# A change to a kernel

A Trainium2 kernel in raw Bass. Each change is traced through the code before it is run; then its result is given, and at the end why.

## The inputs

The reference program's inputs, by name, type and shape:

~~~text
x: float32 [16, 100, 512]
ctx_2048: float32 [16, 361, 512]
mask_BxS2_bk0: bool [16, 361]
g_xattn: float32 [1]
g_ffn: float32 [1]
L0_xattn_norm_w: float32 [512]
L0_xattn_wq: float32 [512, 512]
L0_xattn_wk: float32 [512, 512]
L0_xattn_wv: float32 [512, 512]
L0_xattn_wo: float32 [512, 512]
L0_xattn_wg: float32 [512, 512]
L0_ffn_gate_up_packed: int32 [2816, 64]
L0_ffn_gate_up_scales: float16 [4, 2816]
L0_ffn_down_packed: int32 [512, 176]
L0_ffn_down_scales: float16 [11, 512]
~~~

## The kernel

This version passes the check below. Parts that the changes do not touch are left out, as marked.

~~~python
from contextlib import ExitStack
import numpy as np
import concourse.bass as bass
from concourse import mybir
F32, F32R, BF16, F16 = mybir.dt.float32, mybir.dt.float32r, mybir.dt.bfloat16, mybir.dt.float16
I32, I16, U8 = mybir.dt.int32, mybir.dt.int16, mybir.dt.uint8
ALU = mybir.AluOpType
ACT = mybir.ActivationFunctionType
AXIS_X = mybir.AxisListType.X
B, L, D = 16, 100, 512
M = 361
HEADS, HD = 16, 32
KT = D // 128
NB = 4
GROUPS = B // NB
GT = NB * L
HG = 4
HPG = HEADS // HG
# ... lines 19 to 22 left out
STEPS = HEADS
# ... lines 24 to 38 left out
KINDS = "uduudu"
PIECES = len(KINDS) * (GROUPS - 1)
UP_PIECES, DOWN_PIECES = KINDS.count("u") * (GROUPS - 1), KINDS.count("d") * (GROUPS - 1)
LEFT = [sum(1 if k == "u" else 2 for k in KINDS[:q]) for q in range(len(KINDS) + 1)]
LN_EPS, RMS_EPS = 1e-5, 1e-6
def build(nc, x, ctx_tail, ctx_full, mask, mask_tail, g_xattn, g_ffn, norm_w, wq, wk, wv, wo, wg,
          packed, gu_scales, dn_scales, identity, shifts, x1_dram, gu_dram, dn_dram, out):
    es = ExitStack()
    with es:
# ... lines 48 to 75 left out
        xn = sb(phase_a, "xn", [L, NB, D], F32)
# ... lines 77 to 98 left out
        oT = [sb(phase_a, f"oT_{half}", [128, HG, GT], F32R) for half in ("hi", "lo")]
        gate = [sb(phase_a, f"gate{b}", [L, D], F32) for b in range(NB)]
# ... lines 101 to 104 left out
        left = [sb(phase_a, f"left{s}", [128, 2 * D], F32R) for s in range(2)]
# ... lines 106 to 110 left out
        part = [[[sb(phase_b, f"part{s}_{i}{h}", [128, TG], F32) for h in range(2)] for i in ("gate", "up")] for s in range(2)]
# ... lines 112 to 117 left out
        ssq = sb(phase_b, "ssq", [128, 2], F32)
        ms = sb(phase_b, "ms", [128, 2], F32)
        rrms = sb(phase_b, "rrms", [128, 2], F32)
# ... lines 121 to 127 stand in the diff
        s_mask = sem("mask_loaded")
        s_normw = sem("norm_w_loaded")
        s_gates = sem("gate_scalars_loaded")
        s_w = {name: sem(f"{name}_loaded") for name in ("wq", "wk", "wv", "wg", "wo")}
        s_x = [sem(f"x_loaded{b}") for b in range(NB)]
        s_x1st = [sem(f"x1_stored{b}") for b in range(NB)]
# ... lines 134 to 146 left out
        s_pj, s_pjhi, s_pjlo = sem("projected"), sem("projection_hi"), sem("projection_lo")
        s_g, s_o = sem("gate_projected"), sem("out_projected")
        s_sc, s_max, s_exp = sem("scores_ready"), sem("max_ready"), sem("exp_done")
        s_pt, s_pthi, s_ptlo = sem("probsT_ready"), sem("probsT_hi"), sem("probsT_lo")
        s_pv, s_inv, s_on = sem("attn_ready"), sem("inverse_ready"), sem("attn_normed")
        s_gate, s_gated, s_x1 = sem("gate_ready"), sem("gated_ready"), sem("x1_ready")
# ... lines 153 to 165 left out
        s_dec, s_left, s_kept = sem("piece_decoded"), sem("piece_left"), [sem(f"piece_kept{s}") for s in range(2)]
# ... lines 167 to 172 left out
        s_gu, s_ea, s_ed = sem("gate_up_ready"), sem("group_scaled_act"), sem("group_scaled_dve")
# ... lines 174 to 176 left out
        s_out = [sem(f"out_stored{s}") for s in range(2)]
        block = es.enter_context(nc.Block())
        HI, LO = 0, 1
# ... lines 180 to 187 stand in the diff
            return slice(first % RING, first % RING + count)
        def chunks_beside(j, t):
            chunks = [(n, c) for n in TILES_BESIDE[j] for c in range(FT)]
# ... lines 191 to 200 left out
        def product(out_ap, lhs, rhs, tiles):
            last = None
            for t in range(tiles):
                for p, (a, b) in enumerate(PASSES):
# ... lines 205 to 250 stand in the diff
            return [(g, i)] if not isinstance(g, int) or g < GROUPS else []
        def scores_at(g, i):
            if i % HPG != SCORES_AT:
                return []
            g, hg = (g, i // HPG + 1) if i // HPG + 1 < HG else (g + 1, 0)
            return [(g, hg)] if not isinstance(g, int) or g < GROUPS else []
        def last_step(g, i):
            return (g, i - 1) if i else (g - 1, STEPS - 1)
        def value_cols(name, vh, rows, blk):
            c, half = int(name[1]), "AB".index(name[0])
            cols = slice(HPG * 2 * VW * half, HPG * 2 * VW * (half + 1))
# ... lines 262 to 265 left out
        FULL_JOBS = [f"V{c}" for c in range(CHUNKS)] + ["X"] + [f"{k}{hg}" for hg in range(HG) for k in "KQT"]
        def full_count(b, name):
            return len(FULL_JOBS) * b + FULL_JOBS.index(name) + 1
        SETUP = 8
        FJ, FO = bank[0], bank[1]
        @block.sync
        def _(sp):
            sp.dma_start(gates[:, 0:1], g_xattn.unsqueeze(0).broadcast_to([128, 1])).then_inc(s_gates, 16)
            sp.dma_start(gates[:, 1:2], g_ffn.unsqueeze(0).broadcast_to([128, 1])).then_inc(s_gates, 16)
            for b in range(NB):
                sp.dma_start(xn[:, b, :], x[b]).then_inc(s_x[b], 16)
# ... lines 277 to 279 left out
            def load_tail_mask(g):
                sp.dma_start(mraw[:, :], mask_tail[bass.ds(g, 1), :].broadcast_to([128, KC])).then_inc(s_mraw, 16)
# ... lines 282 to 288 left out
            load_weight("wg", wg)
            load_weight("wo", wo)
            sp.dma_start(shift[:, :], shifts).then_inc(s_shift, 16)
# ... lines 292 to 314 stand in the diff
            def load_scales(g, q):
# ... lines 316 to 336 stand in the diff
                load_piece(g, 1)
                load_scales(g, KINDS.index("d"))
            def load_gate_up(tiles):
                for t in tiles:
                    sp.dma_start(wgu[t][:, :, :].rearrange("p k c -> p (k c)").bitcast(F32), gu_dram[t]).then_inc(s_wgu[t], 16)
            def load_down():
                for c in range(FT):
                    for half in range(2):
                        sp.dma_start(wdn[c][half][:, :].bitcast(F32), dn_dram[2 * (c // 2) + half, :, D * (c % 2):D * (c % 2) + D]).then_inc(s_wdn, 16)
            def all_kept():
                for s in range(2):
                    sp.wait_ge(s_kept[s], 16 * (1 + LEFT[-1] // 2 * (GROUPS - 1)))
            x1_flat = x1_dram.rearrange("b t d -> (b t) d")
            out_flat = out.rearrange("b t d -> (b t) d")
            def load_x1(j):
                sp.dma_start(xb[:, 0:2, :], x1_flat[bass.ds(TG * j, 256), :].rearrange("(m p) d -> p m d", p=128)).then_inc(s_xb, 16)
                sp.dma_start(xb[0:64, 2, :], x1_flat[bass.ds(TG * j + 256, 64), :]).then_inc(s_xb, 16)
            def full_loads(b):
                sp.dma_start(ctx_raw[:, :, 0:M], ctx_full[bass.ds(b, 1)].rearrange("o k p c -> p (o k) c")).then_inc(f_load, 16)
                sp.dma_start(xa[:, 0, :], x[bass.ds(b, 1)].rearrange("o t d -> (o t) d")).then_inc(f_load, 16)
                sp.dma_start(mraw[:, 0:M], mask[bass.ds(b, 1), :].broadcast_to([128, M])).then_inc(f_load, 16)
            def full_store(b):
# ... lines 359 to 364 stand in the diff
                sp.wait_ge(s_pjlo, len(HEAD))
                sp.wait_ge(s_mb, 1)
                full_loads(0)
                with sp.Fori(0, B - 1) as b:
                    full_store(b)
                    full_loads(b + 1)
# ... lines 371 to 378 stand in the diff
                load_x1(0)
                load_down()
            with sp.Else():
                for b in range(NB):
                    sp.sem_inc(s_x1st[b], 16)
                for b in range(2):
# ... lines 385 to 401 stand in the diff
                load_gate_up((5, 6))
                sp.wait_ge(s_pj, split_count(GROUPS - 1, "B2"))
                load_gate_up((0, 1, 2, 3, 4))
                sp.wait_ge(s_pj, split_count(GROUPS - 1, "K3"))
                load_gate_up((7, 8, 9, 10))
                sp.wait_ge(s_g, NB * GROUPS)
                for b in range(NB):
# ... lines 409 to 415 stand in the diff
            def load_residual_tile(n):
                if n >= 2:
                    sp.wait_ge(s_yo, n - 1)
# ... lines 419 to 439 left out
        def _(pool):
            nc.gpsimd.memset(halfpow[:, :], -0.5).then_inc(s_pconst, 1)
            nc.gpsimd.memset(ones[:, :], 1.0).then_inc(s_pconst, 1)
            def mask_bias(g):
                wait_apart(pool, s_mraw, 16 * (g + 1))
                if not isinstance(g, int) or g:
                    wait_apart(pool, s_sc, STEPS * g)
# ... lines 447 to 451 left out
            def layer_pow(g, b):
                pool.wait_ge(s_ln, 3 * (NB * g + b) + 3)
                nc.gpsimd.tensor_tensor(rstd[0:L, b:b + 1], var[0:L, b:b + 1], halfpow[0:L, b:b + 1], ALU.pow)\
                  .then_inc(s_pow, 1)
# ... lines 456 to 464 stand in the diff
                        mask_bias(g + 1)
            def weight_lo(name, k):
                pool.wait_ge(s_whole[name], k + 1)
# ... lines 468 to 471 left out
            for b in range(NB):
                layer_pow(0, b)
            nc.gpsimd.memset(vb[LO][:, :, :, :].bitcast(F32), 0.0).then_inc(s_vones, 1)
            for n, (c, first, count, blk) in enumerate((c, *seg) for c in range(CHUNKS) for seg in SEGMENTS[c]):
                wait_apart(pool, s_vones, n + 2)
                nc.gpsimd.memset(vb[HI][first:first + count, c, blk, :].rearrange("p (h w) -> p h w", w=VW)[:, :, HD:HD + 1].bitcast(F32),
# ... lines 478 to 495 left out
            with pool.Else():
                for i in range(LOOP_FROM):
                    step(0, i)
                with pool.Fori(0, GROUPS - 1) as g:
                    for i in range(LOOP_FROM, STEPS):
                        step(g, i)
                    for i in range(LOOP_FROM):
                        step(g + 1, i)
                for i in range(LOOP_FROM, STEPS):
                    step(GROUPS - 1, i, True)
# ... lines 506 to 526 left out
            for j in range(FGROUPS):
                for t in range(FT):
# ... lines 529 to 535 left out
                    elif j:
# ... lines 537 to 544 left out
        def _(act):
# ... lines 546 to 553 left out
            def ctx_hi(g, k):
                if k == 0:
                    act.wait_ge(s_ctx, 16 * (g + 1))
                    if not isinstance(g, int) or g:
                        act.wait_ge(s_pj, split_count(g - 1, "K3"))
                nc.scalar.activation(ctxT[HI][:, k, :], ctx_raw[:, k, :], ACT.Copy).then_inc(s_ctxhi, 1)
            def job_hi(c, name):
# ... lines 561 to 569 stand in the diff
                if name[0] in "AB":
                    for first, count, blk in SEGMENTS[n]:
                        rows = slice(first, first + count)
                        last = nc.scalar.activation(value_cols(name, HI, rows, blk),
                                                    src[rows, 0:HALF].rearrange("p (h d) -> p h d", d=HD), ACT.Copy)
                elif name[0] == "X":
                    last = nc.scalar.activation(xT[HI][:, :, L * n:L * n + L],
                                                src[:, 0:KT * L].rearrange("p (k t) -> p k t", k=KT), ACT.Copy)
                elif name[0] == "Q":
                    last = nc.scalar.activation(qT[HI][:, :], src[:, 0:GT], ACT.Copy, scale=HD ** -0.5)
                elif name[0] == "K":
# ... lines 581 to 584 left out
            def exp_step(g, i):
                n = STEPS * g + i
                act.wait_ge(s_max, n + 1)
                if not isinstance(n, int) or n >= 2:
                    act.wait_ge(s_pt, n - 1)
                for b in range(NB):
                    cols = slice(TAIL * b, TAIL * b + TAIL)
                    last = nc.scalar.activation(probs[i % 2][:, cols], SC[i % HPG][0:L, cols], ACT.Exp, bias=nmax[:, i % 4, b:b + 1])
                last.then_inc(s_exp, 1)
            def probsT_hi(g, i):
                n = STEPS * g + i
                act.wait_ge(s_pt, n + 1)
                if not isinstance(n, int) or n >= 2:
                    act.wait_ge(s_pv, n - 1)
                nc.scalar.activation(pT[i % 2][HI][:, :, :].rearrange("k c t -> k (c t)"), PT[:, 0:CHUNKS * L],
                                     ACT.Copy).then_inc(s_pthi, 1)
            def step(g, i, last=False):
                probsT_hi(g, i)
                for ahead in step_ahead(g, i):
                    exp_step(*ahead)
                for job in beside(g, i):
                    if job[1][0] != "O":
                        job_hi(*job)
                if last and i in TURNED_AT:
                    mT_hi(0, TURNED_AT[i])
                if not last:
                    for k in CTX_AT.get(i, ()):
                        ctx_hi(g + 1, k)
# ... lines 613 to 633 left out
            def mT_hi(j, m):
                act.wait_ge(s_mt, 3 * j + m + 1)
                rows = ROWS[m]
                nc.scalar.activation(mT[j % 2][HI][:, :, 128 * m:128 * m + rows],
                                     TURNED[:, 0:KT * rows].rearrange("p (k t) -> p k t", k=KT), ACT.Copy).then_inc(s_mthi, 1)
# ... lines 639 to 653 left out
            with act.If(wants_full(act)):
                act.wait_ge(s_vones, 2)
                job_hi(0, "A0")
                act.wait_ge(s_pjlo, len(HEAD))
                with act.Fori(0, B) as b:
# ... lines 659 to 664 left out
                    for hg in range(HG):
                        full_hi(b, f"K{hg}")
                        full_hi(b, f"Q{hg}")
                        for h in range(HPG):
                            n = HEADS * b + HPG * hg + h
                            act.wait_ge(f_max, n + 1)
                            nc.scalar.activation(probs[0][:, :], SC[h][0:L, 0:KC], ACT.Exp, bias=nmax[:, h, 0:1]).then_inc(f_exp, 1)
# ... lines 672 to 676 left out
                    nc.scalar.activation(gate[0][:, :], FJ[0:L, :], ACT.Tanh, scale=0.5).then_inc(f_gate, 1)
# ... lines 678 to 745 left out
        def _(dve):
# ... lines 747 to 755 left out
            def job_lo(c, name):
                n = int(name[1])
                dve.wait_ge(s_pjhi, split_count(c, name))
# ... lines 759 to 770 left out
                elif name[0] == "K":
# ... lines 772 to 775 left out
            def layer_stats(g, b):
                c = 3 * (NB * g + b)
                dve.wait_ge(s_x[b], 16 * (g + 1))
                nc.vector.bn_stats(stats[0:L, b, :], xn[:, b, :]).then_inc(s_ln, 1)
                wait_apart(dve, s_ln, c + 1)
                nc.vector.bn_aggr(mv[0:L, b, :], stats[0:L, b, :]).then_inc(s_ln, 1)
                dve.wait_ge(s_ln, c + 2)
                nc.vector.tensor_scalar(var[0:L, b:b + 1], mv[0:L, b, 1:2], 1.0 + RMS_EPS, LN_EPS * RMS_EPS, ALU.mult, ALU.add)\
                  .then_inc(s_ln, 1)
            def normalise(g, b):
                dve.wait_ge(s_pow, NB * g + b + 1)
                nc.vector.tensor_scalar(xn[:, b, :], xn[:, b, :], mv[0:L, b, 0:1], rstd[0:L, b:b + 1], ALU.subtract, ALU.mult)\
                  .then_inc(s_xn, 1)
            def row_max(g, i):
                dve.wait_ge(s_sc, STEPS * g + i + 1)
                nc.vector.tensor_reduce(nmax[:, i % 4, :], SC[i % HPG][0:L, 0:KC].rearrange("t (b k) -> t b k", b=NB),
                                        AXIS_X, ALU.max, negate=True).then_inc(s_max, 1)
            def probsT_lo(g, i):
                dve.wait_ge(s_pthi, STEPS * g + i + 1)
                nc.vector.tensor_tensor(pT[i % 2][LO][:, :, :].rearrange("k c t -> k (c t)"), PT[:, 0:CHUNKS * L],
                                        pT[i % 2][HI][:, :, :].rearrange("k c t -> k (c t)").bitcast(F32), ALU.subtract)\
                  .then_inc(s_ptlo, 1)
            def attn_norm(g, i):
                n, hg, h = STEPS * g + i, i // HPG, i % HPG
                pv = PV[0:L, 0:NB * VW].rearrange("t (b w) -> t b w", w=VW)
# ... lines 801 to 803 left out
                nc.vector.tensor_tensor(o[hg % 2][:, :, HD * h:HD * h + HD], pv[:, :, 0:HD],
                                        rinv[:, i % 4, :].unsqueeze(2).broadcast_to([L, NB, HD]), ALU.mult).then_inc(s_on, 1)
            def output(g, b):
                n = NB * g + b
                dve.wait_ge(s_gate, n + 1)
                dve.wait_ge(s_o, n + 1)
                nc.vector.scalar_tensor_tensor(gate[b][:, :], gate[b][:, :], 1.0, job_bank(g + 1, f"O{b}")[0:L, :],
                                               ALU.add, ALU.mult).then_inc(s_gated, 1)
                dve.wait_ge(s_gated, n + 1)
# ... lines 813 to 844 stand in the diff
                    for m in (1, 2):
                        ffn_normalise(0, m)
                if last and i in TURNED_AT:
                    mT_lo(0, TURNED_AT[i])
            for b in range(NB):
                layer_stats(0, b)
            for b in range(NB):
                normalise(0, b)
            for k in range(KT):
                weight_lo("wq", k)
                if k >= 2:
                    job_lo(0, f"X{k - 2}")
            for b in (2, 3):
                job_lo(0, f"X{b}")
            for k in range(KT):
                weight_lo("wk", k)
            job_lo(0, "Q0")
# ... lines 862 to 867 left out
            job_lo(0, "K0")
# ... lines 869 to 877 left out
            def decode(g, q, stage):
                n, d = len(KINDS) * g + q, KINDS.count("d") * g + KINDS[:q].count("d")
                word, code = words[q % 2], fp4[:, :]
                down = KINDS[q] == "d"
                if stage == 0:
                    dve.wait_ge(s_words[q % 2], 16 * (len(KINDS) // 2 * g + q // 2 + 1))
                    nc.vector.tensor_scalar(word[:, :], word[:, :], shift[:, 0:1], None, ALU.logical_shift_left).then_inc(s_shifted, 1)
                    if down:
                        dve.wait_ge(s_dscale, 16 * (d + 1))
                        nc.vector.tensor_scalar(scale_a[:, :].bitcast(I16), scale[:, :].bitcast(I16), -2, None,
                                                ALU.bitwise_and).then_inc(s_scale, 1)
                elif stage == 1:
                    dve.wait_ge(s_shifted, 2 * n + 1)
                    nc.vector.tensor_scalar(code, word[:, :], 3, MAGNITUDE, ALU.logical_shift_right, ALU.bitwise_and)\
                      .then_inc(s_shifted, 1)
                    if down:
                        dve.wait_ge(s_scale, d + 1)
                        nc.vector.tensor_tensor(scale[:, :], scale[:, :], scale_a[:, :], ALU.subtract).then_inc(s_scaleb, 1)
                elif stage == 2:
                    dve.wait_ge(s_shifted, 2 * n + 2)
                    nc.vector.scalar_tensor_tensor(code, word[:, :], SIGN, code, ALU.bitwise_and, ALU.bitwise_or).then_inc(s_dec, 1)
                elif stage == 3:
                    dve.wait_ge(s_dec, n + 1)
                    m = LEFT[q]
                    dve.wait_ge(s_kept[m % 2], 16 * (LEFT[-1] // 2 * g + m // 2 + 1))
                    if down:
                        nc.vector.tensor_tensor(left[m % 2][:, :], code.bitcast(F16), scale_a[:, :], ALU.mult).then_inc(s_left, 1)
                    else:
                        nc.vector.tensor_copy(left[m % 2][:, :], code.bitcast(F16)).then_inc(s_left, 1)
                elif down:
                    m = LEFT[q] + 1
                    dve.wait_ge(s_scaleb, d + 1)
                    dve.wait_ge(s_kept[m % 2], 16 * (LEFT[-1] // 2 * g + m // 2 + 1))
                    nc.vector.tensor_tensor(left[m % 2][:, :], code.bitcast(F16), scale[:, :], ALU.mult).then_inc(s_left, 1)
# ... lines 912 to 963 left out
            with dve.If(wants_full(dve)):
                job_lo(0, "A0")
                dve.wait_ge(s_pjlo, len(HEAD))
# ... lines 967 to 974 left out
                with dve.Fori(0, B) as b:
# ... lines 976 to 993 left out
                    for hg in range(HG):
                        full_lo(b, f"K{hg}")
                        full_lo(b, f"Q{hg}")
                        for h in range(HPG):
                            n = HEADS * b + HPG * hg + h
                            dve.wait_ge(f_sc, n + 1)
                            nc.vector.tensor_reduce(nmax[:, h, 0:1], SC[h][0:L, 0:KC], AXIS_X, ALU.max, negate=True).then_inc(f_max, 1)
                            dve.wait_ge(f_pthi, n + 1)
                            nc.vector.tensor_tensor(pT[0][LO][:, :, :].rearrange("k c t -> k (c t)"), PT[:, 0:CHUNKS * L],
# ... lines 1003 to 1005 left out
                            nc.vector.reciprocal(rinv[:, h, 0:1], PV[0:L, HD:HD + 1]).then_inc(f_inv, 1)
                            dve.wait_ge(f_inv, n + 1)
                            nc.vector.tensor_scalar(o[0][:, 0, HD * h:HD * h + HD], PV[0:L, 0:HD], rinv[:, h, 0:1], None, ALU.mult)\
                              .then_inc(f_on, 1)
                        full_lo(b, f"T{hg}")
                    dve.wait_ge(f_gate, b + 1)
                    dve.wait_ge(f_o, b + 1)
                    nc.vector.scalar_tensor_tensor(gate[1][:, :], gate[0][:, :], 1.0, FO[0:L, :], ALU.add, ALU.mult)\
                      .then_inc(f_gated, 1)
                    dve.wait_ge(f_gated, b + 1)
                    nc.vector.scalar_tensor_tensor(xa[:, 0, :], gate[1][:, :], coef_a[0:L, bass.ds(b, 1)], xa[:, 0, :],
                                                   ALU.mult, ALU.add).then_inc(f_x1, 1)
                scales_cast()
                with dve.Fori(0, GROUPS - 1) as g:
                    for q in range(len(KINDS)):
                        for stage in range(5):
                            decode(g, q, stage)
                phase_barrier(dve)
                dve.sem_inc(s_gated, NB * GROUPS)
# ... lines 1025 to 1030 left out
            with dve.Else():
                job_lo(0, "A0")
                for i in range(AHEAD):
                    row_max(0, i)
                job_lo(0, "A1")
                job_lo(0, "A2")
                for i in range(LOOP_FROM):
                    step(0, i)
# ... lines 1039 to 1047 stand in the diff
                job_lo(GROUPS, "T3")
                for b in range(NB):
                    output(GROUPS - 1, b)
            def scale_add(j, t, i, k):
# ... lines 1052 to 1055 left out
                nc.vector.scalar_tensor_tensor(onto, product_bank(j, t, i, k)[:, 0:TG], scale32[:, t, i, k:k + 1], onto,
# ... lines 1057 to 1074 left out
            def output_tile(n):
# ... lines 1076 to 1081 left out
                nc.vector.scalar_tensor_tensor(yo[slot][0:rows, :], bank[6 + slot][0:rows, :], coef_y[0:rows, slot:slot + 1],
                                               xr[slot][0:rows, :], ALU.mult, ALU.add).then_inc(s_yo, 1)
            for j in range(FGROUPS):
                for t in range(FT):
# ... lines 1086 to 1091 left out
                    elif j:
                        times_up(j - 1, FT - 1)
                    if j + 1 < FGROUPS:
                        if t < 3:
                            ffn_stats(j + 1, t)
                        elif t < 6:
# ... lines 1098 to 1103 left out
                    if t in TURN_AT and j + 1 < FGROUPS:
                        mT_lo(j + 1, TURN_AT.index(t))
# ... lines 1106 to 1109 left out
                output_tile(n)
            for n in TILES_BESIDE[FGROUPS]:
                mean_square(n)
# ... lines 1113 to 1133 stand in the diff
                                   lambda a, k: W["wv"][a][:, k, cols], KT)
                elif name[0] == "K":
                    if n == 0:
# ... lines 1137 to 1139 left out
                elif name[0] == "X":
                    pe.wait_ge(s_xn, NB * c + n + 1)
                    for k in range(KT):
                        last = nc.tensor.transpose(dst[:, L * k:L * k + L], xn[:, n, 128 * k:128 * k + 128], ident[0:L, 0:L])
                elif name[0] == "Q":
                    if n == 0:
                        pe.wait_ge(s_pjlo, split_count(c, "X3"))
# ... lines 1147 to 1154 stand in the diff
                    last = product(dst[0:L, :], lambda a, k: xT[a][:, k, L * n:L * n + L], lambda a, k: W["wg"][a][:, k, :], KT)
                    last.then_inc(s_g, 1)
                    return
                else:
                    pe.wait_ge(s_pjlo, split_count(c, "T3"))
# ... lines 1160 to 1162 left out
                last.then_inc(s_pj, 1)
            def scores(g, hg):
                n = STEPS * g + HPG * hg
# ... lines 1166 to 1174 stand in the diff
                    for p, (qh, kh) in enumerate(PASSES):
                        for h in range(HPG):
                            rows = slice(HD * h, HD * h + HD)
                            done = b == NB - 1 and p == 2
                            last = nc.tensor.matmul(SC[h][0:L, keys], qT[qh][rows, L * b:L * b + L], kT[kh][rows, keys],
# ... lines 1180 to 1182 left out
            def transpose_probs(g, i):
                n = STEPS * g + i
                pe.wait_ge(s_exp, n + 1)
                if not isinstance(n, int) or n:
                    pe.wait_ge(s_ptlo, n)
                for c in range(CHUNKS):
                    last = nc.tensor.transpose(PT[:, L * c:L * c + L], probs[i % 2][:, CHUNK * c:CHUNK * c + CHUNK], ident[0:L, 0:L])
                last.then_inc(s_pt, 1)
            def attend(g, i):
                n = STEPS * g + i
                pe.wait_ge(s_ptlo, n + 1)
                if i in (0, STEPS // 2):
                    pe.wait_ge(s_pjlo, split_count(g, "B2" if i else "A2"))
                if not isinstance(n, int) or n:
                    pe.wait_ge(s_on, n)
                for c in (0, 2, 1):
                    for p, (ph, vh) in enumerate(PASSES):
                        last = nc.tensor.matmul(PV[0:L, VW * c:VW * c + 2 * VW].rearrange("t (b w) -> t b w", w=VW), pT[i % 2][ph][:, c, :],
                                                vb[vh][:, c, :, VW * i:VW * i + VW], start=c == 0 and p == 0, stop=c == 1 and p == 2)
                last.then_inc(s_pv, 1)
            def step(g, i, last=False):
                transpose_probs(g, i)
                if not isinstance(g, int) or g or i:
                    attend(*last_step(g, i))
                for ahead in scores_at(g, i):
                    scores(*ahead)
                if isinstance(g, int) and (g, i) == (0, 5):
                    pe.wait_ge(s_split["wg"], KT)
                for c, name in beside(g, i):
                    job(c, name)
                if last and i in TURNED_AT:
                    if i == min(TURNED_AT):
                        pe.wait_ge(s_gate, NB * GROUPS)
                    transpose_tile(0, TURNED_AT[i])
# ... lines 1217 to 1246 left out
            def full_job(b, name):
# ... lines 1248 to 1265 left out
                else:
                    pe.wait_ge(f_on, HEADS * b + HPG * n + HPG)
                    last = nc.tensor.transpose(FJ[:, 0:L], o[0][:, 0, :], ident[0:L, 0:L])
                last.then_inc(f_pj, 1)
            with pe.If(wants_full(pe)):
                for name in ("wg", "wo"):
                    pe.wait_ge(s_split[name], KT)
                pe.wait_ge(s_pjlo, len(HEAD))
                with pe.Fori(0, B) as b:
# ... lines 1275 to 1277 left out
                    for hg in range(HG):
                        full_job(b, f"K{hg}")
                        full_job(b, f"Q{hg}")
                        pe.wait_ge(f_pjlo, full_count(b, f"Q{hg}"))
# ... lines 1282 to 1287 left out
                        for h in range(HPG):
                            n, head = HEADS * b + HPG * hg + h, HPG * hg + h
                            pe.wait_ge(f_exp, n + 1)
                            for c in range(CHUNKS):
                                last = nc.tensor.transpose(PT[:, L * c:L * c + L], probs[0][:, CHUNK * c:CHUNK * c + CHUNK], ident[0:L, 0:L])
# ... lines 1293 to 1296 left out
                            for c in range(CHUNKS):
                                for p, (ph, vh) in enumerate(PASSES):
                                    last = nc.tensor.matmul(PV[0:L, 0:VW], pT[0][ph][:, c, :], vb[vh][:, c, 0, VW * head:VW * head + VW],
                                                            start=c == 0 and p == 0, stop=c == CHUNKS - 1 and p == 2)
                            last.then_inc(f_pv, 1)
                        full_job(b, f"T{hg}")
                    pe.wait_ge(f_pjlo, full_count(b, f"T{HG - 1}"))
# ... lines 1304 to 1308 left out
            with pe.Else():
                scores(0, 0)
                job(0, "A1")
                pe.wait_ge(s_vones, VALUES_SET)
                job(0, "A2")
                for i in range(LOOP_FROM):
                    step(0, i)
                pe.wait_ge(s_split["wo"], KT)
                with pe.Fori(0, GROUPS - 1) as g:
                    for i in range(LOOP_FROM, STEPS):
                        step(g, i)
                    for i in range(LOOP_FROM):
                        step(g + 1, i)
                for i in range(LOOP_FROM, STEPS):
                    step(GROUPS - 1, i, True)
                attend(GROUPS - 1, STEPS - 1)
                pe.wait_ge(s_mtlo, 3)
                job(GROUPS, "T3")
                for b in range(NB):
                    job(GROUPS, f"O{b}")
            def products(j, t, i):
                if t == 0 and i == 0:
                    pe.wait_ge(s_mtlo, 3 * j + 3)
                if j == 0:
# ... lines 1333 to 1340 stand in the diff
                    last.then_inc(s_gu, 1)
            def down(n, c):
                rows, slot = OTILES[n], n % 2
# ... lines 1344 to 1349 left out
                for p, (a, b) in enumerate(PASSES):
                    last = nc.tensor.matmul(bank[6 + slot][0:rows, :], hT[a][:, c, cols], wdn[c][b][:, :],
                                            start=c == 0 and p == 0, stop=c == FT - 1 and p == 2)
                last.then_inc(s_dn, 1)
            for j in range(FGROUPS):
                for t in range(FT):
                    for m in range(3):
                        if t == TURN_AT[m] and j + 1 < FGROUPS:
# ... lines 1358 to 1375 left out
def lay_out(inputs):
    a = {k: np.asarray(v) for k, v in inputs.items()}
    ctx = a["ctx_2048"]
    keep = a["mask_BxS2_bk0"]
# ... lines 1380 to 1384 left out
        both = [hidden_order(w[:, i * FF:(i + 1) * FF], 1).reshape(w.shape[0], FT, 1, 128) for i in range(2)]
# ... lines 1386 to 1420 left out
~~~

## The check

Each version is built for the chip and then run in the instruction-level simulator with its race detector on. The run must end, and the outputs must be finite and agree with the reference within bounds. A version can fail by a data race, a semaphore race, a deadlock, NaN or inf, wrong values, a read of memory that it has not written, or a refusal by the build. The simulator fills memory that was never written with NaN and refuses most reads of bytes that still belong to an earlier tile.

## Change 1, to the kernel above

~~~diff
--- before.py
+++ after.py
@@ -121,7 +121,7 @@
         coef_y = sb(phase_b, "coef_y", [128, 2], F32)
         phase_b.close()
         bank = [es.enter_context(nc.psum_tensor(f"bank{i}", [128, 512], F32)) for i in range(8)]
-        PJ, SC, PT, PV = bank[0:2], bank[2:6], bank[6], bank[7]
+        SC, PT, PV = bank[2:6], bank[6], bank[7]
         FLAGS = bank[7]
         s_ident = sem("identity_loaded")
         s_shift, s_scales = sem("shifts_loaded"), sem("gate_up_scales_loaded")
@@ -180,8 +180,8 @@
         def wait_apart(engine, semaphore, value):
             engine.wait_ge(semaphore, value)
             engine.sem_inc(s_apart, 1)
-        ROUND, TURNED = (2, 3, 4, 5, 0), bank[1]
-        TURN_AT = (5, 6, 7)
+        ROUND, TURNED = (5, 2, 0, 3, 4), bank[1]
+        TURN_AT = (5, 7, 9)
         def product_bank(j, t, i, k):
             return bank[ROUND[(2 * KT * (FT * j + t) + KT * i + k) % len(ROUND)]]
         def ring(first, count):
@@ -205,46 +205,64 @@
                     last = nc.tensor.matmul(out_ap, lhs(a, t), rhs(b, t), start=t == 0 and p == 0,
                                             stop=t == tiles - 1 and p == 2)
             return last
-        CYCLE = ["X0", "X1", "X2", "X3", "Q0", "K0", "T2", "A0", "A1", "A2", "Q1", "B0", "K1", "T3", "B1", "O0", "O1", "B2",
-                 "Q2", "O2", "O3", "K2", "T0", "G0", "Q3", "K3", "G1", "T1", "G2", "G3"]
-        OF_LAST = ("T2", "T3", "O0", "O1", "O2", "O3")
-        SPLIT_JOBS = [n for n in CYCLE if n[0] in "XQKABT"]
         HEAD = ["X0", "X1", "X2", "X3", "Q0", "K0", "A0"]
         BESIDE = {0: ["Q1", "B0"], 1: ["K1", "T3", "B1"], 2: ["O0"], 3: ["O1", "B2"], 4: ["Q2", "O2"], 5: ["O3", "K2", "T0"],
-                  6: ["G0"], 7: ["Q3"], 8: ["K3", "G1"], 9: ["T1", "G2"], 10: ["G3"], 11: ["X0", "X1"], 12: ["X2", "X3", "Q0"],
-                  13: ["K0", "T2"], 14: ["A0"], 15: ["A1", "A2"]}
-        LOOP_FROM, NEXT_FROM = 6, 11
-        NORM_AT = {6: 0, 7: 1, 8: 2, 9: 3}
-        CTX_AT = {9: (0, 1), 10: (2,), 11: (3,)}
+                  6: ["G0"], 7: ["Q3", "G1"], 8: ["K3", "X0"], 9: ["T1", "G2", "X1"], 10: ["G3", "X2"], 11: ["X3", "K0"],
+                  12: ["Q0"], 13: ["T2", "A0"], 14: ["A1"], 15: ["A2"]}
+        LOOP_FROM, AHEAD, SCORES_AT = 6, 2, 2
+        IN_STEPS = []
+        for i in range(LOOP_FROM, LOOP_FROM + STEPS):
+            IN_STEPS += ([f"S{(i // HPG + 1) % HG}"] if i % HPG == SCORES_AT else []) + BESIDE[i % STEPS]
+        USERS = IN_STEPS[IN_STEPS.index("X0"):] + IN_STEPS[:IN_STEPS.index("X0")]
+        OF_LAST = [n for n in USERS if n[0] in "GTO" and n not in IN_STEPS[:IN_STEPS.index("X0")] and n != "T0"]
+        OF_LAST += [n for n in ("S2", "S3") if n not in IN_STEPS[:IN_STEPS.index("X0")]]
+        CYCLE = [n for n in USERS if n[0] != "S"]
+        SPLIT_JOBS = [n for n in CYCLE if n[0] in "XQKABT"]
+        NORM_AT = {6: (0, 1), 7: (2, 3)}
+        CTX_AT = {9: (0, 1), 10: (2, 3)}
         MASK_AT = 11
-        AHEAD = 2
-        SCORES_AT = 2
-        PIECE_AT = {8 + q: q for q in range(len(KINDS))}
+        STAGES = [(q, stage) for q in range(len(KINDS)) for stage in range(5 if KINDS[q] == "d" else 4)]
+        DECODE_AT = {((LOOP_FROM + n // 2) % STEPS, 1): STAGES[n:n + 2] for n in range(0, len(STAGES), 2)}
+        CONTEXT_AT = 13
         STATS_AT, TURNED_AT = 12, {13: 0, 14: 1, 15: 2}
-        FIRST_CYCLE = [n for n in CYCLE if n not in OF_LAST]
+        FIRST_CYCLE = HEAD + [n for n in CYCLE if n not in OF_LAST and n not in HEAD]
         LAST_CYCLE = [n for n in CYCLE if n in OF_LAST]
         SPLIT_OF_LAST = sum(n[0] == "T" for n in OF_LAST)
         def order(c):
             return {0: FIRST_CYCLE, GROUPS: LAST_CYCLE}.get(c, CYCLE) if isinstance(c, int) else CYCLE
+        BANK_OF = dict(G0=0, Q3=2, G1=1, K3=0, X0=3, T1=2, G2=1, X1=0, G3=1, X2=0, X3=2, K0=1, Q0=0, T2=2, A0=1, A1=0, A2=2,
+                       Q1=1, B0=3, K1=0, T3=2, B1=3, O0=1, O1=0, B2=2, Q2=1, O2=0, O3=1, K2=0, T0=1)
+        BANK_OF_LAST = {**BANK_OF, **dict(O0=0, O1=1, O2=3, O3=4)}
+        def users(c):
+            if not isinstance(c, int) or 0 < c < GROUPS:
+                return USERS
+            if c == GROUPS:
+                return [n for n in USERS if n in OF_LAST]
+            return HEAD + [n for n in USERS if n not in OF_LAST and n not in HEAD]
+        def bank_of(c, name):
+            return (BANK_OF_LAST if isinstance(c, int) and c == GROUPS else BANK_OF)[name]
         def job_bank(c, name):
-            return PJ[order(c).index(name) % 2]
+            return bank[bank_of(c, name)]
         def split_count(c, name):
             if isinstance(c, int) and c in (0, GROUPS):
                 before = len(SPLIT_JOBS) * c - SPLIT_OF_LAST if c else 0
                 return before + [n for n in order(c) if n in SPLIT_JOBS].index(name) + 1
             return len(SPLIT_JOBS) * c - SPLIT_OF_LAST + SPLIT_JOBS.index(name) + 1
+        def owner(c, name):
+            return c - 1 if name in OF_LAST else c
         def exists(c, name):
             return not isinstance(c, int) or (1 <= c if name in OF_LAST else 0 <= c < GROUPS)
-        def before_in_bank(c, name):
-            at = order(c).index(name) - 2
-            while at < 0:
-                c = c - 1
+        def before_in_bank(c, name, number):
+            while True:
+                at = users(c).index(name) if name else len(users(c))
+                for other in reversed(users(c)[:at]):
+                    if number in range(2, 6) if other[0] == "S" else bank_of(c, other) == number:
+                        return c, other
+                c, name = c - 1, None
                 if isinstance(c, int) and c < 0:
                     return None
-                at += len(order(c))
-            return c, order(c)[at]
         def beside(g, i):
-            jobs = [(g + 1 if i >= NEXT_FROM or n in OF_LAST and i > LOOP_FROM else g, n) for n in BESIDE[i]]
+            jobs = [(g + (i >= LOOP_FROM and IN_STEPS.index(n) >= IN_STEPS.index("X0")), n) for n in BESIDE[i]]
             return [job for job in jobs if exists(*job)]
         def step_ahead(g, i):
             g, i = (g, i + AHEAD) if i + AHEAD < STEPS else (g + 1, i + AHEAD - STEPS)
@@ -292,23 +310,26 @@
             sp.dma_start(scale16[:, :], gu_scales).then_inc(s_scales, 16)
             def load_residual(g, b):
                 sp.dma_start(xa[:, b % 2, :], x[bass.ds(NB * g + b, 1)].rearrange("o t d -> (o t) d")).then_inc(s_xa[b % 2], 16)
-            def load_next(g):
-                for b in range(NB):
-                    sp.wait_ge(s_pj, split_count(g, f"X{b}"))
-                    sp.dma_start(xn[:, b, :], x[bass.ds(NB * (g + 1) + b, 1)].rearrange("o t d -> (o t) d")).then_inc(s_x[b], 16)
+            def load_tokens(g, b):
+                sp.wait_ge(s_pj, split_count(g, f"X{b}"))
+                sp.dma_start(xn[:, b, :], x[bass.ds(NB * (g + 1) + b, 1)].rearrange("o t d -> (o t) d")).then_inc(s_x[b], 16)
+            def load_context(g):
                 wait_apart(sp, s_ctxlo, KT * (g + 1))
                 sp.dma_start(ctx_raw[:, :, :], ctx_tail[bass.ds(g + 1, 1)].rearrange("o p k c -> (o p) k c")).then_inc(s_ctx, 16)
                 wait_apart(sp, s_mb, g + 1)
                 load_tail_mask(g + 1)
-            def outputs(g, last):
+            def load_next(g):
                 for b in range(NB):
-                    sp.wait_ge(s_x1, NB * g + b + 1)
-                    sp.dma_start(x1_dram[bass.ds(NB * g + b, 1)].rearrange("o t d -> (o t) d"), gate[b][:, :])\
-                      .then_inc(s_x1st[b], 16)
-                    if b + 2 < NB:
-                        load_residual(g, b + 2)
-                    elif not last:
-                        load_residual(g + 1, b - 2)
+                    load_tokens(g, b)
+                load_context(g)
+            def output(g, b, last=False):
+                sp.wait_ge(s_x1, NB * g + b + 1)
+                sp.dma_start(x1_dram[bass.ds(NB * g + b, 1)].rearrange("o t d -> (o t) d"), gate[b][:, :])\
+                  .then_inc(s_x1st[b], 16)
+                if b + 2 < NB:
+                    load_residual(g, b + 2)
+                elif not last:
+                    load_residual(g + 1, b - 2)
             def load_piece(g, q):
                 sp.dma_start(words[q % 2][:, :], packed[bass.ds(len(KINDS) * g + q, 1), :, :].broadcast_to([4, 32, D]))\
                   .then_inc(s_words[q % 2], 16)
@@ -316,21 +337,21 @@
                 d = KINDS[:q].count("d")
                 sp.dma_start(scale[:, :], dn_scales[bass.ds(KINDS.count("d") * g + d, 1), :].broadcast_to([128, 2 * D]))\
                   .then_inc(s_dscale, 16)
-            def keep_piece(g, q):
-                for r in range(LEFT[q + 1] - LEFT[q]):
-                    sp.wait_ge(s_left, LEFT[-1] * g + LEFT[q] + r + 1)
-                    if KINDS[q] == "u":
-                        to = gu_dram[bass.ds(KINDS.count("u") * g + KINDS[:q].count("u"), 1), :, :]
-                    else:
-                        to = dn_dram[bass.ds(2 * (KINDS.count("d") * g + KINDS[:q].count("d")) + r, 1), :, :]
-                    s = (LEFT[q] + r) % 2
-                    sp.dma_start(to.rearrange("o p c -> (o p) c"), left[s][:, :].bitcast(F32)).then_inc(s_kept[s], 16)
-            def next_piece(g, q):
-                if q + 2 < len(KINDS):
+            def keep(g, q, r):
+                sp.wait_ge(s_left, LEFT[-1] * g + LEFT[q] + r + 1)
+                if KINDS[q] == "u":
+                    to = gu_dram[bass.ds(KINDS.count("u") * g + KINDS[:q].count("u"), 1), :, :]
+                else:
+                    to = dn_dram[bass.ds(2 * (KINDS.count("d") * g + KINDS[:q].count("d")) + r, 1), :, :]
+                s = (LEFT[q] + r) % 2
+                sp.dma_start(to.rearrange("o p c -> (o p) c"), left[s][:, :].bitcast(F32)).then_inc(s_kept[s], 16)
+            def behind_decoding(g, q, stage):
+                if stage == 2 and q + 2 < len(KINDS):
                     sp.wait_ge(s_dec, len(KINDS) * g + q + 1)
                     load_piece(g, q + 2)
-                keep_piece(g, q)
-                if KINDS[q] == "d" and "d" in KINDS[q + 1:]:
+                elif stage > 2:
+                    keep(g, q, stage - 3)
+                if stage == 4 and "d" in KINDS[q + 1:]:
                     load_scales(g, KINDS.index("d", q + 1))
             def pieces_before(g):
                 load_piece(g, 0)
@@ -359,6 +380,20 @@
                 sp.wait_ge(f_x1, b + 1)
                 sp.dma_start(x1_dram[bass.ds(b, 1)].rearrange("o t d -> (o t) d"), xa[:, 0, :]).then_inc(f_st, 16)
                 sp.wait_ge(f_st, 16 * (b + 1))
+            def cycle(g, last=False):
+                pieces_before(g)
+                for i in range(LOOP_FROM, LOOP_FROM + STEPS):
+                    i %= STEPS
+                    for place in range(3):
+                        for unit in DECODE_AT.get((i, place), ()):
+                            behind_decoding(g, *unit)
+                    for name in BESIDE[i]:
+                        if name[0] == "X" and not last:
+                            load_tokens(g + 1, int(name[1]))
+                        elif name[0] == "O":
+                            output(g, int(name[1]))
+                    if i == CONTEXT_AT and not last:
+                        load_context(g + 1)
             for s in range(2):
                 sp.sem_inc(s_kept[s], 16)
             with sp.If(wants_full(sp)):
@@ -371,8 +406,8 @@
                 full_store(B - 1)
                 with sp.Fori(0, GROUPS - 1) as g:
                     pieces_before(g)
-                    for q in range(len(KINDS)):
-                        next_piece(g, q)
+                    for unit in STAGES:
+                        behind_decoding(g, *unit)
                 all_kept()
                 phase_barrier(sp)
                 load_gate_up(range(FT))
@@ -385,17 +420,8 @@
                     load_residual(0, b)
                 load_next(0)
                 with sp.Fori(0, GROUPS - 2) as g:
-                    pieces_before(g)
-                    for q in range(4):
-                        next_piece(g, q)
-                    load_next(g + 1)
-                    for q in range(4, len(KINDS)):
-                        next_piece(g, q)
-                    outputs(g, False)
-                pieces_before(GROUPS - 2)
-                for q in range(len(KINDS)):
-                    next_piece(GROUPS - 2, q)
-                outputs(GROUPS - 2, False)
+                    cycle(g)
+                cycle(GROUPS - 2, True)
                 all_kept()
                 sp.wait_ge(s_ctxlo, KT * GROUPS)
                 sp.wait_ge(s_pj, split_count(GROUPS - 1, "X3"))
@@ -409,7 +435,8 @@
                     sp.wait_ge(s_x1st[b], 32)
                 load_x1(0)
                 load_down()
-                outputs(GROUPS - 1, True)
+                for b in range(NB):
+                    output(GROUPS - 1, b, True)
                 for b in range(NB):
                     sp.wait_ge(s_x1st[b], 16 * (GROUPS + 1))
             sp.sem_inc(s_stored, 1)
@@ -456,9 +483,9 @@
             def step(g, i, last=False):
                 if last and i == STATS_AT:
                     ffn_rstd(0)
-                if not last and i in NORM_AT:
-                    layer_pow(g + 1, NORM_AT[i])
                 if not last:
+                    for b in NORM_AT.get(i, ()):
+                        layer_pow(g + 1, b)
                     for k in CTX_AT.get(i, ()):
                         ctx_lo(g + 1, k)
                     if i == MASK_AT:
@@ -561,9 +588,9 @@
                 n = int(name[1])
                 src = job_bank(c, name)
                 if name[0] == "G":
-                    act.wait_ge(s_g, NB * c + n + 1)
-                    if not isinstance(c, int) or c:
-                        act.wait_ge(s_x1st[n], 16 * c + 16)
+                    act.wait_ge(s_g, NB * owner(c, name) + n + 1)
+                    if not isinstance(owner(c, name), int) or owner(c, name):
+                        act.wait_ge(s_x1st[n], 16 * owner(c, name) + 16)
                     nc.scalar.activation(gate[n][:, :], src[0:L, :], ACT.Tanh, scale=0.5).then_inc(s_gate, 1)
                     return
                 act.wait_ge(s_pj, split_count(c, name))
@@ -813,32 +840,33 @@
                 dve.wait_ge(s_xa[b % 2], 32 * g + 16 * (b // 2 + 1))
                 nc.vector.scalar_tensor_tensor(gate[b][:, :], gate[b][:, :], coef_a[0:L, bass.ds(n, 1)], xa[:, b % 2, :],
                                                ALU.mult, ALU.add).then_inc(s_x1, 1)
-            def step(g, i, last=False):
-                def dequant(stage):
-                    if not last and i in PIECE_AT:
-                        decode(g, PIECE_AT[i], stage)
+            def step(g, i, last=False, cycle=None):
+                def dequant(place):
+                    if cycle is not None:
+                        for q, stage in DECODE_AT.get((i, place), ()):
+                            decode(cycle, q, stage)
                 probsT_lo(g, i)
                 dequant(0)
                 if not isinstance(g, int) or g or i:
                     attn_norm(*last_step(g, i))
-                dequant(1)
                 for ahead in step_ahead(g, i):
                     row_max(*ahead)
-                dequant(2)
-                if not last and i in NORM_AT:
-                    layer_stats(g + 1, NORM_AT[i])
+                dequant(1)
+                if not last:
+                    for b in NORM_AT.get(i, ()):
+                        layer_stats(g + 1, b)
                 if last and i == STATS_AT:
                     for m in range(3):
                         ffn_stats(0, m)
-                dequant(3)
                 for c, name in beside(g, i):
                     if name[0] == "O":
                         output(c - 1, int(name[1]))
                     elif name[0] != "G":
                         job_lo(c, name)
-                if not last and i - 1 in NORM_AT:
-                    normalise(g + 1, NORM_AT[i - 1])
-                dequant(4)
+                if not last:
+                    for b in NORM_AT.get(i - 1, ()):
+                        normalise(g + 1, b)
+                dequant(2)
                 if last and i == STATS_AT:
                     ffn_normalise(0, 0)
                 elif last and i == STATS_AT + 1:
@@ -1039,9 +1067,9 @@
                 scales_cast()
                 with dve.Fori(0, GROUPS - 1) as g:
                     for i in range(LOOP_FROM, STEPS):
-                        step(g, i)
+                        step(g, i, cycle=g)
                     for i in range(LOOP_FROM):
-                        step(g + 1, i)
+                        step(g + 1, i, cycle=g)
                 for i in range(LOOP_FROM, STEPS):
                     step(GROUPS - 1, i, True)
                 attn_norm(GROUPS - 1, STEPS - 1)
@@ -1113,21 +1141,24 @@
                 output_tile(n)
         @block.tensor
         def _(pe):
-            def open_bank(c, name):
-                before = before_in_bank(c, name)
+            def open_bank(c, name, number):
+                before = before_in_bank(c, name, number)
                 if before is None:
                     return
                 c, other = before
-                if other[0] == "G":
-                    pe.wait_ge(s_gate, NB * c + int(other[1]) + 1)
+                n = int(other[1])
+                if other[0] == "S":
+                    pe.wait_ge(s_exp, STEPS * owner(c, other) + HPG * n + number - 1)
+                elif other[0] == "G":
+                    pe.wait_ge(s_gate, NB * owner(c, other) + n + 1)
                 elif other[0] == "O":
-                    pe.wait_ge(s_gated, NB * (c - 1) + int(other[1]) + 1)
+                    pe.wait_ge(s_gated, NB * (c - 1) + n + 1)
                 else:
                     pe.wait_ge(s_pjlo, split_count(c, other))
             def job(c, name):
                 n = int(name[1])
                 dst = job_bank(c, name)
-                open_bank(c, name)
+                open_bank(c, name, bank_of(c, name))
                 if name[0] in "AB":
                     cols = slice(HALF * "AB".index(name[0]), HALF * "AB".index(name[0]) + HALF)
                     last = product(dst[:, 0:HALF], lambda a, k: ctxT[a][:, k, CHUNK * n:CHUNK * n + CHUNK],
@@ -1147,8 +1178,7 @@
                     last = product(dst[:, 0:GT], lambda a, k: W["wq"][a][:, k, 128 * n:128 * n + 128],
                                    lambda a, k: xT[a][:, k, :], KT)
                 elif name[0] == "T":
-                    owner = c - 1 if name in OF_LAST else c
-                    pe.wait_ge(s_on, STEPS * owner + HPG * n + HPG)
+                    pe.wait_ge(s_on, STEPS * owner(c, name) + HPG * n + HPG)
                     for b in range(NB):
                         last = nc.tensor.transpose(dst[:, L * b:L * b + L], o[n % 2][:, b, :], ident[0:L, 0:L])
                 elif name[0] == "G":
@@ -1166,9 +1196,8 @@
                 pe.wait_ge(s_pjlo, split_count(g, max(f"K{hg}", f"Q{hg}", key=CYCLE.index)))
                 if hg == 0:
                     pe.wait_ge(s_mb, g + 1)
-                if not isinstance(n, int) or n:
-                    pe.wait_ge(s_exp, n)
                 for h in range(HPG):
+                    open_bank(g + 1 if f"S{hg}" in OF_LAST else g, f"S{hg}", 2 + h)
                     nc.tensor.matmul(SC[h][0:L, 0:KC], ones[HD * h:HD * h + 1, :], mb[HD * h:HD * h + 1, :], start=True, stop=False)
                 for b in range(NB):
                     keys = slice(TAIL * b, TAIL * b + TAIL)
@@ -1333,8 +1362,10 @@
                     pe.wait_ge(s_wgu[t], 16)
                 for k in range(KT):
                     open_bank_of(FT * j + t, KT * i + k)
-                    if j == 0 and t == 0 and KT * i + k == len(ROUND) - 1:
-                        pe.wait_ge(s_gated, NB * GROUPS)
+                    if j == 0 and t == 0:
+                        for b in range(NB):
+                            if product_bank(j, t, i, k) is job_bank(GROUPS, f"O{b}"):
+                                pe.wait_ge(s_gated, NB * (GROUPS - 1) + b + 1)
                     for half in (HI, LO):
                         last = nc.tensor.matmul(product_bank(j, t, i, k)[:, 0:TG], wgu[t][:, k, 128 * i:128 * i + 128], mT[j % 2][half][:, k, :],
                                                 start=half == HI, stop=half == LO)
~~~

### Trace

1. The diff in order:
   - The name PJ goes; SC, PT and PV keep banks 2-5, 6 and 7.
   - ROUND becomes (5,2,0,3,4), TURN_AT (5,7,9); TURNED stays bank 1.
   - CYCLE and OF_LAST are derived from IN_STEPS; BESIDE, NORM_AT, CTX_AT and DECODE_AT are new; BANK_OF gives each job a bank from 0-3.
   - `before_in_bank` searches per bank and counts scores as users of banks 2-5.
   - The sync queue interleaves token loads, context loads, stores and decoded pieces by step.
   - Pool and vector do two normalisations per step, and vector two decode stages per step.
   - Gate waits use `owner`; `scores` opens each bank; the first FFN products wait for the O jobs by bank.

2. The lists by hand. IN_STEPS starts S2,G0,Q3,G1,K3 (five names), then X0. USERS is X0,T1,G2,X1,S3,G3,X2,X3,K0,Q0,T2,A0,S0,A1,A2,Q1,B0,K1,T3,B1,S1,O0,O1,B2,Q2,O2,O3,K2,T0,S2,G0,Q3,G1,K3. OF_LAST is T1,G2,G3,T2,T3,O0-O3,S3. SPLIT_JOBS has 22 names, 3 of them of the last group, so cycle 0 has 19 and cycle 1 starts at 22-3=19. Issue order per step is scores and then BESIDE, the same as USERS.

3. Does `max(..., key=CYCLE.index)` wait for K0 in group 0? HEAD puts Q0 at 5 and K0 at 6, while CYCLE has K0 before Q0, so `scores(0, 0)` waits only for s_pjlo >= 5. A0 is in bank 1, and before it in `users(0)` stands K0, also bank 1. `open_bank` therefore makes PE wait for s_pjlo >= 6 at A0. The full branch waits for len(HEAD) right at its start, and the Else branch starts PE at `scores(0, 0)` and `A1`, so A0 precedes it. The PE queue is in order, so K0's low half is covered.

4. Is each bank shared by scores and jobs handed over? Exp of head 4k+h runs on act at step 4k-2+h.
   - Bank 2: S2 at step 6, Q3 at 7 waits for exp of head 8 (act step 6), T1 at 9, S3 at 10, X3 at 11, T2 at 13, S0 at 14, A2 at 15, T3 at 1, S1 at 2, B2 at 3.
   - Bank 3: S2 consumed at 7, X0 at 8, S3 at 10 (consumed at 11), S0 at 14 (consumed at 15), B0 at 0, B1 at 1, S1 at 2.
   - Banks 4 and 5 hold scores only; head 3's exp is at step 1 and S1 comes at 2.
   The value `STEPS * owner + HPG * n + number - 1` is, for S2, g=0, bank 2, 8+1=9: exactly head 8's exp. Every wait looks to an earlier step, so there is no cycle here.

5. The removed `pe.wait_ge(s_exp, n)` also kept nmax slots apart. Slot i%4 belongs to the same head as bank 2+h. PE waited for the old exp when it opened that bank for the next user, and `row_max` waits for s_sc from the later matmul. The slot is free.

6. Symbolic cycles at the first trip, c=0. G0 (bank 0) looks back to K2, G1 (bank 1) to T0, S2 bank 2 to B2. All come after T1,T2,T3 in SPLIT_JOBS, so `22*0 - 3 + index + 1` is right (T0: 17). X0 at c=1 wraps in bank 3 to S2 of cycle 0, which exists. No wait names a job missing from cycle 0.

7. The last cycle, c=4: T1 looks to Q3 of 3, G2 to G1, S3 to T1 and S2, T2 to S3 bank 2, O0 to K3, O1 to G3, O2 and O3 to S3 heads 13 and 14 (s_exp 62 and 63). TURNED is bank 1, used from step 13 after `s_gate >= NB * GROUPS`; O1 comes after s_mtlo 3. FFN products: bank 5 was freed by head 15's exp, bank 2 by T3's low half (O jobs wait for it), and banks 0, 3, 4 wait for s_gated 13, 15, 16. Bank 1 is next turned after 16. All are covered.

8. Operand reuse. Q0 and K0 (steps 12, 11) follow S3 at 10; K3 at 8 precedes ctx_hi at 9, which waits for it. X0,X1 follow G0,G1 and Q3; G2 (9) precedes X2 (10), G3 precedes X3. T1 at 9 needs s_on 16g+8, met at step 8; o[1] is next written at step 13, after vector's own T1 low half at 9. O3 precedes T0 in step 5, so oT slice 0 is still read before it changes.

9. Normalisation: stats of 0,1 at step 6, of 2,3 at 7; normalise at the ends of 7 and 8. X0 is at 8 and X2 at 10. Pool does the powers at 6 and 7 in the same order as s_ln counts (3 per b). Ends well in time.

10. Decoding: 26 stages, two per step, at steps 6-15 and 0-2. `cycle=g` on both halves matches the queue's `cycle(g)`. Word 2 is loaded at (0,2), step 7, and needed at step 10; word 3 at step 9, needed at 12. Stage (1,4) writes left[0] and needs s_kept[0] 32 (g=0), from the keep at step 7. The next `pieces_before` comes after keep(5,0) and keep(4,1), so words and scale are consumed. Tokens: X0 at step 8 releases the load, with no wait on a later step.

11. Stores: O0-O3 at steps 2-5 of g+1 are outputs of g; G0 with owner g at step 6 needs s_x1st 16g+16, which is the initial 16 plus g stores. G2 has c=g+1, owner g, the same count. The residual for b+2 is loaded after s_x1 of b.

12. Prelude: X2 and X1 share bank 0, so X2 waits for X1's low half, which vector does in `k=3` before X2's. A2 in bank 2 needs s_exp 1 before it. Vector does row_max 0 and 1 before A1 and A2; act's Else prelude is left out, so its order cannot be confirmed. Likewise the FFN queue's left-out lines are only assumed to follow TURN_AT; t=9 precedes the last of j's tiles wherever FT exceeds 9 (tiles 0-10 are loaded).

13. No printed access is unordered and no printed wait is circular. The riskiest new access is scores in banks that jobs also use, closed by `open_bank(g + 1 if f"S{hg}" in OF_LAST else g, f"S{hg}", 2 + h)`. What is left is the unseen prelude order, which could hang. The forecast is a pass.

Verdict before the run: it passes the check (chance of passing: 80 in 100).

### Result

The version passed the check. It also gave the right result on a Trainium2 chip.

## Why change 1 passed

A near version failed with a data race:

~~~text
PsumBankConflict: PSUM bank conflict (core 0): DVE READ(bank3) and the earlier PE WRITE(bank3) both use PSUM bank 3, partitions 0-31, and nothing orders them: the earlier instruction is PE instruction #2801 and engine DVE is only synchronized with PE instructions through #2785.
Prior Instruction I-7906 :  PE Matmult out=[dt.float32@bank3_set:[[512, 128], [1, 320]]] in=[dt.float32r@mT0_lo_set+320:[[1280, 128], [1, 320]], dt.float32r@wgu0_set+256:[[1024, 128], [1, 128]]] start_tensor_calc=False stop_tensor_calc=True tile_size=(128, 128) tile_position=(0, 0)  update:S[gate_up_ready]++1
[cut]
~~~

From that version to this one:

~~~diff
--- before.py
+++ after.py
@@ -181,5 +181,5 @@
             engine.wait_ge(semaphore, value)
             engine.sem_inc(s_apart, 1)
-        ROUND, TURNED = (2, 3, 4, 5, 0), bank[1]
+        ROUND, TURNED = (5, 2, 0, 3, 4), bank[1]
         TURN_AT = (5, 7, 9)
         def product_bank(j, t, i, k):
@@ -1363,6 +1363,8 @@
                 for k in range(KT):
                     open_bank_of(FT * j + t, KT * i + k)
-                    if j == 0 and t == 0 and KT * i + k == len(ROUND) - 1:
-                        pe.wait_ge(s_gated, NB * GROUPS)
+                    if j == 0 and t == 0:
+                        for b in range(NB):
+                            if product_bank(j, t, i, k) is job_bank(GROUPS, f"O{b}"):
+                                pe.wait_ge(s_gated, NB * (GROUPS - 1) + b + 1)
                     for half in (HI, LO):
                         last = nc.tensor.matmul(product_bank(j, t, i, k)[:, 0:TG], wgu[t][:, k, 128 * i:128 * i + 128], mT[j % 2][half][:, k, :],
~~~

The place most easily broken is the handover from the last output jobs to the first FFN products. `BANK_OF_LAST` puts O0, O1, O2, O3 in banks 0, 1, 3, 4, and vector's `output` reads those banks until it raises s_gated.

The near version kept `ROUND` as (2, 3, 4, 5, 0) and waited only at product `len(ROUND) - 1`, index 4, bank 0. Its message names a PE write of bank 3 with operands `mT0_lo_set+320` and `wgu0_set+256`: i = 0, k = 1, the low half, so product index 1. The vector read of bank 3 is likely the `output` of O2; the message does not name that instruction. Nothing ordered the two.

The passing version waits per bank: `if product_bank(j, t, i, k) is job_bank(GROUPS, f"O{b}"):` and then s_gated >= 13, 15, 16 for banks 0, 3, 4. These are products 2, 3 and 4, because `ROUND` now opens with banks 5 and 2, which hold no output. In the kernel before the change the O jobs stood in `PJ`, banks 0 and 1, so the one wait at bank 0 sufficed.

The rule comes from the message; the Trainium skill's PSUM page agrees that two engines on one bank and quadrant must be ordered.

The trace in hindsight. Step 7 decided it: it matched banks 0, 3 and 4 to s_gated 13, 15 and 16, although step 13 names scores as the riskiest place.

Step 4 is false twice. "Banks 4 and 5 hold scores only": `BANK_OF_LAST` puts O3 in bank 4, as step 7 itself uses. "Every wait looks to an earlier step": O3 and T0 are both bank 1 in step 5, so T0 waits on s_gated of the same step; no cycle follows, since O3 is issued first.

Step 12 rests on left-out lines for act's prelude and the FFN turns, and step 3 infers A0's place. The pass settles the doubt about a hang there. Step 12's bound is off by one: t=9 precedes the last tile only where FT exceeds 10, which tiles 0-10 satisfy.

To carry over. When a change moves the last results of one phase into other PSUM banks, list every bank the next phase writes first and check that a wait on each result's reader precedes the first write to that bank.
